# A change to a kernel

A Trainium2 kernel in raw Bass. Each change is traced through the code before it is run; then its result is given, and at the end why.

## The inputs

From the reference program:

~~~python
kernel_name = 'mk_decoder_preln_d1_seqx_r4_e64f81'
~~~

The reference program's inputs, by name, type and shape:

~~~text
x: float32 [8, 256, 512]
ctx_2048: float32 [8, 256, 512]
L0_attn_Wq: float32 [512, 512]
L0_attn_Wk: float32 [512, 128]
L0_attn_Wv: float32 [512, 128]
L0_attn_Wo: float32 [512, 512]
L0_xattn_ssm_kernel: float32 [32, 512]
L0_xattn_D: float32 [32]
L0_ffn_w_gate: float32 [2048, 512]
L0_ffn_w_up: float32 [2048, 512]
L0_ffn_w_down: float32 [512, 2048]
L0_ffn_subln_weight: float32 [2048]
~~~

## The kernel

This version passes the check below. Parts that the changes do not touch are left out, as marked.

~~~python
from contextlib import ExitStack
import concourse.bass as bass
from concourse import mybir
ALU = mybir.AluOpType
ACT = mybir.ActivationFunctionType
AX = mybir.AxisListType
BF16 = mybir.dt.bfloat16
F32 = mybir.dt.float32
F32R = mybir.dt.float32r
I32 = mybir.dt.int32
P = 128
B, T, C = 8, 256, 512
TT = T // P
CK = C // P
HKV, G, DH = 4, 4, 32
HQ = HKV * G
NV = TT * HKV
H2, HD = 32, 8
L = C
LB = L // P
PAIRS = HD * (HD + 1) // 2
WIDE = 64
CW = HD + HD // 2
# ... lines 24 to 30 left out
LN_EPS, RMS_EPS, SUB_EPS, Q_EPS = 1e-5, 1.1920929e-07, 1e-6, 1e-5
# ... lines 32 to 35 left out
        self.sem, self.per = sem, per
    def at(self, turn, n):
        return turn * self.per + n
def wait(eng, signal, turn, n):
    eng.wait_ge(signal.sem, signal.at(turn, n))
def apart(eng):
# ... lines 42 to 62 stand in the diff
    qx = sb("qx", [P, HKV, G * T])
    kparts = sb("kparts", [P, NV, 2, 2, DH])
# ... lines 65 to 83 stand in the diff
    s_sc, s_e, s_vo, s_den, s_pv = sig("s_sc", 16), sig("s_e", 16), sig("s_vo"), sig("s_den", 2), sig("s_pv", 2)
    s_rd, s_y, s_wo = sig("s_rd", 2), sig("s_y", 2), sig("s_wo", 2)
    s_sso, s_ve3, s_ro, s_x1 = sig("s_sso", 2), sig("s_ve3"), sig("s_ro"), sig("s_x1", 2)
    s_bn2, s_mv2, s_ve4, s_rs4, s_xn2 = sig("s_bn2", 2), sig("s_mv2", 2), sig("s_ve4"), sig("s_rs4"), sig("s_xn2", 2)
    s_q2t, s_q2e = sig("s_q2t", 2), sig("s_q2e", 2)
    d_ws = [sig("d_ws0"), sig("d_ws1")]
# ... lines 90 to 96 stand in the diff
        def spread_q(i):
            wait(sp, s_qhi, i, 2)
            wait(sp, s_qlo, i, 2)
            for kv in range(HKV):
                for row in range(4):
                    sp.dma_start(qx[row * DH:(row + 1) * DH, kv, :], qpart[row % 2][kv * DH:(kv + 1) * DH, :]
# ... lines 103 to 112 stand in the diff
        sp.dma_start(kp[:, P - 1:P - 1 + L], ssm).then_inc(d_k.sem, 16)
        sp.dma_start(dk[:], dskip.rearrange("(h o) -> h o", o=1)).then_inc(d_k.sem, 16)
        spread_q(0)
        sp.wait_ge(c_kp.sem, 1)
        sp.wait_ge(c_pad.sem, 2)
        sp.dma_start(krows[:, :], kp[:]).then_inc(d_kp.sem, 16)
        for r in range(2):
            sp.dma_start(wst[:, r, :].rearrange("p (b n) -> p b n", n=C),
                         wall[r * 4:(r + 1) * 4].rearrange("b p n -> p b n")).then_inc(d_ws[r].sem, 16)
        spread_q(1)
        with sp.Fori(2, B - 1) as i:
            spread_q(i)
            for r in range(2):
                wait(sp, s_abs, i - 2, r + 1)
                sp.dma_start(wst[:, r, :].rearrange("p (b n) -> p b n", n=C),
                             wall[bass.ds((i - 1) * 8 + r * 4, 4)].rearrange("b p n -> p b n")
                             ).then_inc(d_ws[r].sem, 16)
        spread_q(B - 1)
        sp.wait_ge(d_kp.sem, 16)
        for r in range(2):
            load_toeplitz(sp, m, krows, r, r)
        for r in range(2):
            load_context(sp, m, ctxt, r, r)
        for r in range(2):
            sp.wait_ge(m.s_kv.sem, r + 1)
# ... lines 138 to 157 stand in the diff
        def qk_transpose(i, after=True):
            wait(pe, s_klo, i, 1)
            for t in range(TT):
                wait(pe, s_qn, i, t + 1)
                if after:
                    wait(pe, s_q2e, i - 2, t + 1)
                for k in range(CK):
                    mm = pe.transpose(TB[:, t, k * P:(k + 1) * P], qn[:, t, k * P:(k + 1) * P], m.ident[:])
                mm.then_inc(s_qt.sem, 1)
            for kv in range(HKV):
                for t in range(TT):
                    mm = pe.transpose(MB[:, kv // 2, (kv % 2 * TT + t) * P:(kv % 2 * TT + t + 1) * P],
                                      kparts[:, t * HKV + kv, :, :, :].rearrange("p a b d -> p (a b d)"), m.ident[:])
                if kv % 2 == 1:
# ... lines 172 to 181 stand in the diff
                      qx[:, kv, gp * C:(gp + 1) * C].bitcast(F32R), start=True, stop=True).then_inc(s_sc.sem, 1)
        def q2_transpose(i, t, has_next=True):
            wait(pe, s_xn2, i, t + 1)
            if has_next:
                wait(pe, s_klo, i + 2, 1)
# ... lines 187 to 272 stand in the diff
        turn(B - 1, has_next=False)
        pe.wait_ge(m.d_toep[0].sem, 16)
        pe.wait_ge(m.s_kv.sem, 1)
        pe.wait_ge(c_mean.sem, 1)
        convolutions(pe, m, 0).then_inc(m.s_conv.sem, 1)
        for t in range(TT):
            wait(pe, s_q2e, B - 2, t + 1)
# ... lines 280 to 293 stand in the diff
            if not first:
                wait(act, s_vo, i - 1, 1)
# ... lines 296 to 303 stand in the diff
                act.copy(qpart[0].rearrange("p (g t) -> p g t", g=G)[:, :, t * P:(t + 1) * P].bitcast(F32R),
                         TB[:, t, :].rearrange("p (k t) -> p k t", k=CK)).then_inc(s_qhi.sem, 1)
            for h in range(2):
                wait(act, s_kt, i, h + 1)
                act.copy(kx[:, 2 * h:2 * h + 2, :].rearrange("p k t -> p (k t)").bitcast(F32R), MB[:, h, :]
                         ).then_inc(s_kx.sem, 1)
        def exponential(i, n):
            kv, s, gp = score(n)
            if n == 0:
                wait(act, s_ks, i, 1)
            wait(act, s_sc, i, n + 1)
            c = s * HKV + kv
            act.activation(pt[:, s, kv, gp * C:(gp + 1) * C], SB[:, n % 2, :],
                           ACT.Exp, scale=kscale[:, c:c + 1]).then_inc(s_e.sem, 1)
        def q2_out(i, t):
            wait(act, s_q2t, i, t + 1)
            act.copy(m.qo.rearrange("p l b n -> p l (b n)")[:, :, bass.ds(i * T + t * P, P)],
                     TB[:, t, :].rearrange("p (k t) -> p k t", k=CK)).then_inc(s_q2e.sem, 1)
        def project(i, has_prev):
            for t in range(TT):
                wait(act, s_wo, i, t + 1)
                if t == 0 and has_prev:
# ... lines 326 to 332 stand in the diff
                act.wait_ge(d_ws[r].sem, i * 16)
                act.activation(wst[:, r, :], wst[:, r, :], ACT.Abs,
# ... lines 335 to 374 stand in the diff
        for t in range(TT):
            q_square(1, t, bank=OB)
        turn(0, has_prev=False)
        with act.Fori(1, B - 2) as i:
            turn(i)
        turn(B - 2)
# ... lines 381 to 384 left out
    def _(dve):
        def row(i, t):
            return m.x[:, bass.ds(t * B + i, 1), :].rearrange("p o c -> p (o c)")
        def layer_norm_stats(i, stats, mv, ve, bn, agg, var):
            apart(dve)
            for t in range(TT):
                nc.vector.bn_stats(stats[:, t, :], row(i, t)).then_inc(bn.sem, 1)
            for t in range(TT):
                wait(dve, bn, i, t + 1)
                apart(dve)
# ... lines 395 to 408 stand in the diff
            nc.vector.tensor_tensor(kparts[:, :, 1, :, :].bitcast(F32R),
                                    TB[:, 0, 0:TT * P].rearrange("p (n d) -> p n d", d=DH)[:, :, None, :]
# ... lines 411 to 422 stand in the diff
            wait(dve, s_nr, i, 1)
            nc.vector.tensor_scalar(rqk[:].bitcast(I32), nt[:].bitcast(I32), -1.0, RSQRT_GUESS, ALU.mult, ALU.add
                                    ).then_inc(s_nr.sem, 1)
            for k in range(3):
                wait(dve, s_nr, i, 3 * k + 2)
                nc.vector.tensor_tensor(nt[:], rqk[:], rqk[:], ALU.mult).then_inc(s_nr.sem, 1)
                wait(dve, s_nr, i, 3 * k + 3)
                nc.vector.scalar_tensor_tensor(nt[:], nt[:], -0.5, ve2[:], ALU.mult, ALU.mult).then_inc(s_nr.sem, 1)
                wait(dve, s_nr, i, 3 * k + 4)
                nc.vector.scalar_tensor_tensor(rqk[:], nt[:], 1.5, rqk[:], ALU.add, ALU.mult).then_inc(s_nr.sem, 1)
        def q_normalise(i, bank=MB):
            wait(dve, s_nr, i, 11)
# ... lines 435 to 446 stand in the diff
                             for qp in (qpart[1], qpart[0]))
                wait(dve, s_qhi, i, t + 1)
                nc.vector.tensor_tensor(low.bitcast(F32R), TB[:, t, :].rearrange("p (k t) -> p k t", k=CK), high,
                                        ALU.subtract).then_inc(s_qlo.sem, 1)
# ... lines 451 to 461 stand in the diff
            nc.vector.tensor_scalar(ve3[:], sso[:], 1.0 / C, RMS_EPS, ALU.mult, ALU.add).then_inc(s_ve3.sem, 1)
            wait(dve, s_ro, i, 1)
            for t in range(TT):
                nc.vector.scalar_tensor_tensor(row(i, t), OB[:, t, :], ro[:, t:t + 1], row(i, t),
                                               ALU.mult, ALU.add).then_inc(s_x1.sem, 1)
            wait(dve, s_x1, i, 2)
            layer_norm_stats(i, stats2, mv2, ve4, s_bn2, s_mv2, s_ve4)
            wait(dve, s_rs4, i, 1)
            for t in range(TT):
                nc.vector.tensor_scalar(xn2[:, t, :], row(i, t), mv2[:, t, 0:1], rs4[:, t:t + 1],
                                        ALU.subtract, ALU.mult).then_inc(s_xn2.sem, 1)
        def weight_sums():
            dve.wait_ge(s_abs.sem, WCH)
            nc.vector.tensor_reduce(wsum[:], m.wabs.rearrange("p (w k) -> p w k", w=3), AX.X, ALU.add
                                    ).then_inc(c_sum.sem, 1)
        def weight_means():
            dve.wait_ge(c_tot.sem, 1)
            nc.vector.tensor_scalar(m.wmean[:], MB[:, 0, 0:3], 1.0 / (FF * C), Q_EPS, ALU.mult, ALU.max
                                    ).then_inc(c_mean.sem, 1)
            dve.wait_ge(c_mean.sem, 1)
# ... lines 482 to 507 stand in the diff
        nc.vector.memset(half[:], -0.5).then_inc(c_half.sem, 1)
        nc.vector.memset(m.ones[:], 1.0).then_inc(c_ones.sem, 1)
        nc.vector.memset(m.magic[:, 0:1], MAGIC).then_inc(c_ones.sem, 1)
# ... lines 511 to 532 stand in the diff
        def power(out, var, signal_in, signal_out, i):
            wait(pool, signal_in, i, 1)
            nc.gpsimd.tensor_tensor(out[:], var[:], half[:], ALU.pow).then_inc(signal_out.sem, 1)
        def values(i, first=False):
# ... lines 537 to 551 stand in the diff
                                pattern=[[-1, P]], channel_multiplier=1).then_inc(c_ident.sem, 1)
# ... lines 553 to 568 stand in the diff
    eng.dma_start(m.ctx[r].rearrange("p n d -> p (n d)"), ctxt[bass.ds(h, 1)].rearrange("o p n -> (o p) n")
                  ).then_inc(m.d_ctx[r].sem, 16)
def window(t, at, *dims):
    return bass.AP(t.tensor, t.offset + at, [t.ap[0], *[list(d) for d in dims]])
def context_products(nc, m, r, first):
    c, kv = m.ctx[r][:], m.kv[r].rearrange("p l (b s) -> p (l b) s", s=PAIRS)
# ... lines 575 to 578 left out
    if first == 0:
        whole.then_inc(m.s_sq.sem, 1)
    return nc.gpsimd.tensor_tensor(kv[:, :, HD * HD // 2:PAIRS], c[:, :, 0:HD // 2], c[:, :, HD // 2:HD], ALU.mult)
def convolutions(pe, m, r):
    for lb in range(LB):
        for d in range(lb + 1):
            mm = pe.matmul(m.ps[:, LB * r + lb, :].rearrange("p (b s) -> p b s", s=WIDE)[:, :, 0:PAIRS],
# ... lines 586 to 589 left out
def convolve(nc, ctx, m, ctxt, wall, krows):
    def sb(name, shape, dt=F32):
        return ctx.enter_context(nc.sbuf_tensor(name, shape, dt))
    def sig(name, per=1):
        return Signal(ctx.enter_context(nc.semaphore(name)), per)
    NB = LB * B
    wst = m.wst
    wt = m.wt.rearrange("p a (b n) -> p (a b) n", n=C)
    qo = m.qo.rearrange("p l b n -> p (l b) n")
# ... lines 599 to 603 left out
    s_sq = m.s_sq
# ... lines 605 to 607 left out
    def sums(r):
        return m.ps[:, LB * r:LB * (r + 1), :].rearrange("p l (b s) -> p (l b) s", s=WIDE)
    def multiply(dve, h, r):
# ... lines 611 to 616 left out
        nc.vector.tensor_tensor(z[r][:, :, :, H].rearrange("p n (a j) -> p n a j", j=H),
                                y[:, :, H * HD:PAIRS][:, :, None, :].broadcast_to([P, NB, 2, H]),
                                window(q, H, (2 * HD, NB), (H, 2), (1, H)), ALU.mult).then_inc(s_z1.sem, 1)
    def add_up(dve, h, r):
# ... lines 621 to 623 left out
        nc.vector.tensor_reduce(qo[:, :, bass.ds(h * HD, HD)], z[r][:], AX.X, ALU.add).then_inc(s_red.sem, 1)
# ... lines 625 to 632 left out
        def weights(i, s, first=False):
# ... lines 634 to 652 left out
        def multiply_shifted(h, r, first=False):
# ... lines 654 to 661 left out
        def turn(i, r, first=False):
            h = 2 * i + r
            pool.wait_ge(m.s_conv.sem, h - 1)
            pool.wait_ge(m.d_ctx[r].sem, 16 * (i + 1))
            context_products(nc, m, r, 1).then_inc(m.s_kv.sem, 1)
            multiply_shifted(h - 2, r, first)
# ... lines 668 to 686 left out
        def empty(h, r, first=False):
# ... lines 688 to 697 left out
        def double(h, r, first=False):
# ... lines 699 to 713 left out
        def turn(i, first=False):
            for r in range(2):
                empty(2 * i + r, r, first)
                squares(2 * i + r + 2, r, i + 2)
                ternary(i, 2 * r)
                double(2 * i + r + 2, r)
                if r == 0:
                    ternary(i, 1)
        for r in range(2):
            double(r, r, first=True)
        turn(0, first=True)
# ... lines 725 to 740 left out
def ffn(nc, ctx, m, g, out, multiply, add_up):
    def sb(name, shape, dt=F32):
        return ctx.enter_context(nc.sbuf_tensor(name, shape, dt))
    def two(name, shape, dt=F32):
        return [sb(f"{name}{r}", shape, dt) for r in range(2)]
    def sig(name, per=1):
        return Signal(ctx.enter_context(nc.semaphore("f_" + name)), per)
    IC = FF // C
    FK = FF // P
    gate_w, up_w = m.wt[:, 0:4, :], m.wt[:, 4:8, :]
    down_w = m.wt[:, 8:12, :].rearrange("p a (b n) -> p (a b) n", n=C)
    qo = m.qo.rearrange("p l b n -> p l (b n)")
# ... lines 753 to 758 left out
    st, mv, ve, rs = sb("st", [P, 6]), sb("mv3", [P, 2]), sb("ve", [P, 1]), sb("rs", [P, 1])
    xn, xq32, xq = sb("xn3", [P, C]), sb("xq32", [P, C]), two("xq", [P, C], BF16)
# ... lines 761 to 775 left out
    GB, UB, TB, NB, DB = m.ps[:, 0:2, :], m.ps[:, 2:4, :], m.ps[:, 4, :], m.ps[:, 5:7, :], m.ps[:, 7, :]
# ... lines 777 to 779 left out
    d_g, c_ident, c_half, c_w3 = (sig(n) for n in ("g_in", "ident", "half", "w3"))
    s_turned, s_x2, s_bn, s_mv, s_ve, s_rs, s_xn = (sig(n) for n in (
# ... lines 782 to 793 left out
        turn(0, 0, after=False, last=False)
        turn(1, 1, last=False)
        turn(2, 0, stored=False)
        turn(3, 1, stored=False)
# ... lines 798 to 835 left out
    def tensor(pe):
        def turn_conv_part(t, part=conv_part, bank=TB):
# ... lines 838 to 840 left out
            for k in range(LB):
                mm = pe.transpose(bank[:, k * P:(k + 1) * P], part[:, k, :], m.ident[:])
            mm.then_inc(s_turned.sem, 1)
        def turn_rows(t, r, bank=tbb, behind=True):
# ... lines 845 to 850 left out
        def turn_act(t, r, first=False):
# ... lines 852 to 854 left out
            for k in range(FK):
                mm = pe.transpose(nbb[:, k * P:(k + 1) * P], act8[r][:, k * P:(k + 1) * P], identb[:])
            mm.then_inc(s_a8t.sem, 1)
        def down(t, first=False):
# ... lines 859 to 862 left out
            for k in range(FK):
                if k % (FK // 2) == 0:
                    wait(pe, s_a8e, t, k // (FK // 2) + 1)
                mm = pe.matmul(DB, act8t[:, k, :], down_w[:, k, :], start=(k == 0), stop=(k == FK - 1))
            mm.then_inc(s_dn.sem, 1)
        def turn(t, r, after=True, last=True, rows=True, more=True, stored=True, pair=None):
            wait(pe, s_xqe, t, 1)
            for n in range(IC):
                if n >= 2:
                    wait(pe, s_a, t, n - 1)
                elif after:
                    wait(pe, s_a, t - 1, n + 3)
                for bank, wt, s in ((GB, gate_w, s_g), (UB, up_w, s_u)):
                    for k in range(CK):
                        mm = pe.matmul(bank[:, n % 2, :], xqt[r][:, k, :], wt[:, k, n * C:(n + 1) * C],
                                       start=(k == 0), stop=(k == CK - 1))
                    mm.then_inc(s.sem, 1)
                if n == 0 and rows:
                    turn_conv_part(t + 2)
                if n == 1 and last:
                    turn_act(t - 2, r, first=not stored and r == 0)
                if n == 2 and more:
                    turn_rows(t + 1, 1 - r, behind=rows)
            if last:
                down(t - 2, first=not stored and r == 0)
# ... lines 888 to 904 left out
        def square(t, n, after=True):
# ... lines 906 to 912 left out
        def rows_out(t, r, bank=tbb):
# ... lines 914 to 918 left out
        def turn(t, r, after=True, last=True, rows=True, more=True, stored=True, pair=None):
            relu(t, 0)
            relu(t, 1)
            square(t, 0, after)
            relu(t, 2)
            square(t, 1)
            if more:
                rows_out(t + 1, 1 - r)
            relu(t, 3)
            square(t, 2)
            if after:
                quantise(t - 1, 1 - r)
            square(t, 3)
# ... lines 932 to 934 left out
    def vector(dve):
        def row(t):
            return m.x[:, bass.ds(t, 1), :].rearrange("p o c -> p (o c)")
        def rows_x2(t, bank=TB):
# ... lines 939 to 948 left out
        def rows_var(t):
            wait(dve, s_mv, t, 1)
            nc.vector.tensor_scalar(ve[:], mv[:, 1:2], LN_EPS, None, ALU.add).then_inc(s_ve.sem, 1)
# ... lines 952 to 974 left out
        def chunk(t, n, after=True):
# ... lines 976 to 1020 left out
        def turn(t, r, after=True, last=True, rows=True, more=True, stored=True, pair=None):
            chunk(t, 0, after)
            if not after:
                rows_norm(t + 1)
                rows_greatest(t + 1)
                rows_scale(t + 1)
            if rows:
                rows_x2(t + 2)
            if after:
                greatest(t - 1, 3, 1 - r)
            if rows:
                rows_stats(t + 2)
            chunk(t, 1, after)
            if not after:
                rows_int(t + 1, 1 - r)
            if after:
                scale(t - 1, 1 - r)
            if rows:
                rows_mean(t + 2)
            if last:
                act_out(t - 2, 0)
            if after:
                scale_b(t - 1, 1 - r)
            if rows:
                rows_var(t + 2)
            greatest(t, 0, r)
            chunk(t, 2)
            if last:
                act_out(t - 2, 1)
            greatest(t, 1, r)
            if rows:
                rows_norm(t + 2)
            chunk(t, 3)
            if rows:
                rows_greatest(t + 2)
                rows_scale(t + 2)
            greatest(t, 2, r)
            if rows:
                rows_int(t + 2, r)
            if last:
                final(t - 2, r, pair - 1 if stored else None)
# ... lines 1062 to 1093 left out
    def gpsimd(pool):
        def power(out, var, ready, done, t):
            wait(pool, ready, t, 1)
            nc.gpsimd.tensor_tensor(out[:], var[:], half[:], ALU.pow).then_inc(done.sem, 1)
# ... lines 1098 to 1101 left out
        def integers(t, r):
            wait(pool, s_a32, t, 1)
            apart(pool)
            nc.gpsimd.tensor_scalar(act8[r][:], act32, 1.0, -MAGIC, ALU.mult, ALU.add).then_inc(s_a8.sem, 1)
        def turn(t, r, after=True, last=True, rows=True, more=True, stored=True, pair=None):
            weigh(t, 0, r)
            if after:
                power(r4, var, s_var, s_r4, t - 1)
            weigh(t, 1, r)
            if rows:
                power(rs, ve, s_ve, s_rs, t + 2)
            weigh(t, 2, r)
            weigh(t, 3, r)
            if after:
                integers(t - 1, 1 - r)
        nc.gpsimd.memset(identb[:], 0.0).then_inc(c_ident.sem, 1)
        pool.wait_ge(c_ident.sem, 1)
        nc.gpsimd.affine_select(out=identb[:], in_=identb[:], compare_op=ALU.not_equal, fill=1.0, base=0,
                                pattern=[[-1, P]], channel_multiplier=1).then_inc(c_ident.sem, 1)
        pool.wait_ge(c_half.sem, 1)
        power(rs, ve, s_ve, s_rs, 0)
        power(rs, ve, s_ve, s_rs, 1)
        pool.wait_ge(d_g.sem, 16)
        schedule(turn, pool.Fori)
        power(r4, var, s_var, s_r4, NT - 1)
        integers(NT - 1, 1)
# ... lines 1128 to 1134 stand in the diff
            return ctx.enter_context(nc.sbuf_tensor(name, shape, dt))
        m = Memory()
        m.x = sb("x_all", [P, NT, C])
        m.qo = sb("qo", [P, LB, B, T])
        m.big = sb("big", [P, 8192])[:]
        m.ident, m.ones = sb("ident", [P, P]), sb("ones", [P, P])
        m.magic = sb("magic", [P, 2])
        m.wabs, m.wscale, m.wmean = sb("wabs", [P, WCH]), sb("wscale", [P, PIECES]), sb("wmean", [P, 3])
        m.ps = ctx.enter_context(nc.psum_tensor("ps", [P, 8, 512], F32))
        m.toep = [sb(f"toep{r}", [P, L]) for r in range(2)]
        m.kv = [sb(f"kv{r}", [P, LB, B * PAIRS]) for r in range(2)]
        m.ctx = [sb(f"ctx{r}", [P, LB * B, CW]) for r in range(2)]
        m.d_ctx = [Signal(ctx.enter_context(nc.semaphore(f"d_ctx{r}")), 16) for r in range(2)]
        m.d_toep = [Signal(ctx.enter_context(nc.semaphore(f"d_toep{r}")), 16) for r in range(2)]
# ... lines 1149 to 1155 stand in the diff
            nc, ctx, m, ctxt, wall, krows)
        ffn_sync, ffn_tensor, ffn_scalar, ffn_vector, ffn_gpsimd = ffn(nc, ctx, m, g, out, multiply, add_up)
        block = ctx.enter_context(nc.Block())
        @block.sync
# ... lines 1160 to 1178 left out
def kernel(**inputs):
# ... lines 1180 to 1183 left out
    wq = f["L0_attn_Wq"].reshape(C, HKV, G, DH).transpose(0, 2, 1, 3).reshape(C, C)
    wo = f["L0_attn_Wo"].reshape(HKV, G, DH, C).transpose(1, 0, 2, 3).reshape(C, C)
    ctxt = f["ctx_2048"].transpose(2, 0, 1).reshape(LB, P, B, T)[:, ::-1].transpose(1, 0, 2, 3)
    ctxt = ctxt.reshape(P, LB * B, H2, HD).transpose(2, 0, 1, 3)
    ctxt = np.concatenate([ctxt, ctxt[..., 0:CW - HD]], -1).reshape(H2, P, LB * B * CW)
    wall = np.concatenate([
# ... lines 1190 to 1196 stand in the diff
    nc = bacc.Bacc("TRN2", target_bir_lowering=False, num_devices=1)
    aps = [nc.dram_tensor(f"in_{k}", v.shape, mybir.dt.from_np(v.dtype), kind="ExternalInput").ap()
           for k, v in arrays.items()]
    out = nc.dram_tensor("out_y", (B, T, C), F32, kind="ExternalOutput").ap()
    decoder_layer(nc, *aps, out)
    r = run_bass_kernel_spmd(nc, [{f"in_{k}": v for k, v in arrays.items()}], core_ids=[0])
    return r.results[0]["out_y"]
~~~

## The check

Each version is built for the chip and then run in the instruction-level simulator with its race detector on. The run must end, and the outputs must be finite and agree with the reference within bounds. A version can fail by a data race, a semaphore race, a deadlock, NaN or inf, wrong values, a read of memory that it has not written, or a refusal by the build. The simulator fills memory that was never written with NaN and refuses most reads of bytes that still belong to an earlier tile.

## Change 1, to the kernel above

~~~diff
--- before.py
+++ after.py
@@ -42,21 +42,21 @@
     eng.nop(nofuse=True)
 def spread(ap, n):
     return ap[:, :, None].broadcast_to([ap.shape[0], ap.shape[1], n])
-def attention(nc, ctx, m, x, ctxt, wq, wv, wo, ssm, dskip, wall, krows):
+def attention(nc, ctx, m, x, xt, ctxt, wq, wv, wo, ssm, dskip, wall, krows):
     def sb(name, shape, dt=F32):
         return ctx.enter_context(nc.sbuf_tensor(name, shape, dt))
     def sig(name, per=1):
         return Signal(ctx.enter_context(nc.semaphore(name)), per)
-    NH = NV + TT * HQ
+    NH = HKV + HQ
     wq_s, wv_s, wo_s = sb("wq_s", [P, CK, C]), sb("wv_s", [P, CK, P]), sb("wo_s", [P, CK, C])
     stats, mv = sb("stats", [P, TT, 6]), sb("mv", [P, TT, 2])
+    ev1 = sb("ev1", [P, TT])
     stats2, mv2 = sb("stats2", [P, TT, 6]), sb("mv2", [P, TT, 2])
     ve1, rs1, ve4, rs4 = (sb(n, [P, TT]) for n in ("ve1", "rs1", "ve4", "rs4"))
     sso, ve3, ro = (sb(n, [P, TT]) for n in ("sso", "ve3", "ro"))
-    xn, xt = sb("xn", [P, TT, C]), sb("xt", [P, CK, T])
     xn2 = sb("xn2", [P, TT, C])
-    sq = sb("sq", [P, NH * DH])
-    ssq, ve2, rqk, nt = (sb(n, [P, NH]) for n in ("ssq", "ve2", "rqk", "nt"))
+    sq = sb("sq", [P, TT, NH * DH])
+    ssq, ve2, rqk, nt = (sb(n, [P, TT, NH]) for n in ("ssq", "ve2", "rqk", "nt"))
     kscale = sb("kscale", [P, NV])
     qn, vn = sb("qn", [P, TT, C]), sb("vn", [P, TT, P])
     qpart = [m.kv[r].rearrange("p l n -> p (l n)")[:, 0:G * T] for r in range(2)]
@@ -65,19 +65,23 @@
     kx = sb("kx", [P, HKV, T])
     vo = sb("vo", [P, TT, P])
     pt = m.big.rearrange("p (s k n) -> p s k n", s=TT, k=HKV)
+    pts = sb("pts", [P, 6, C])
     yt = sb("yt", [P, G, T])
-    osq = sb("osq", [P, C])
+    osq = sq[:, 0, 0:C]
     half = sb("half", [P, TT])
     wsum, wrec = sb("wsum", [P, 3]), sb("wrec", [P, 3])
     kp, dk = sb("kp", [H2, KROW]), sb("dk", [H2, 1])
     wst = m.wst
     SB, MB, OB, TB = m.ps[:, 0:2, :], m.ps[:, 2:4, :], m.ps[:, 4:6, :], m.ps[:, 6:8, :]
+    value_bank, weight_bank = (OB[:, 0, :], SB[:, 1, :]), (OB[:, 1, :], SB[:, 0, :])
     d_wv, d_wq, d_wo, d_x0, d_x1, d_x = (sig(n) for n in ("d_wv", "d_wq", "d_wo", "d_x0", "d_x1", "d_x"))
+    d_xt0, d_xt1, d_xt = (sig(n) for n in ("d_xt0", "d_xt1", "d_xt"))
+    c_wqsum, c_wvsum, c_wq, c_wv = (sig(n) for n in ("c_wqsum", "c_wvsum", "c_wq", "c_wv"))
     d_k, d_kp = sig("d_k"), sig("d_kp")
     d_qx = [sig(f"d_qx{kv}", 4 * 16) for kv in range(HKV)]
     c_ident, c_half, c_ones, c_pad, c_kp = (sig(n) for n in ("c_ident", "c_half", "c_ones", "c_pad", "c_kp"))
-    s_bn1, s_mv1, s_ve1, s_rs1, s_xn = sig("s_bn1", 2), sig("s_mv1", 2), sig("s_ve1"), sig("s_rs1"), sig("s_xn", 2)
-    s_xt, s_xte, s_q, s_v = sig("s_xt", 2), sig("s_xte", 2), sig("s_q", 2), sig("s_v")
+    s_bn1, s_mv1, s_ve1, s_ev1, s_rs1 = sig("s_bn1", 2), sig("s_mv1", 2), sig("s_ve1"), sig("s_ev1"), sig("s_rs1")
+    s_q, s_v, s_ps = sig("s_q", 2), sig("s_v"), sig("s_ps", 2 * HKV)
     s_sq, s_vn, s_khi, s_klo = sig("s_sq", 3), sig("s_vn"), sig("s_khi"), sig("s_klo")
     s_ssq, s_ve2, s_nr, s_qn, s_ks = sig("s_ssq", 2), sig("s_ve2"), sig("s_nr", 11), sig("s_qn", 2), sig("s_ks")
     s_qt, s_qhi, s_qlo, s_kt, s_kx = sig("s_qt", 2), sig("s_qhi", 2), sig("s_qlo", 2), sig("s_kt", 2), sig("s_kx", 2)
@@ -90,7 +94,7 @@
     s_abs = sig("s_abs", 2)
     c_sum, c_tot, c_mean, c_scale = (sig(n) for n in ("c_sum", "c_tot", "c_mean", "c_scale"))
     def score(n):
-        return n // 4, n // 2 % 2, n % 2
+        return n // 2 % HKV, n % 2, n // (2 * HKV)
     block = ctx.enter_context(nc.Block())
     @block.sync
     def _(sp):
@@ -103,10 +107,14 @@
                                  ).then_inc(d_qx[kv].sem, 16)
         x_in = x.rearrange("b (t p) c -> p b t c", p=P)
         x_all = m.x.rearrange("p (t b) c -> p b t c", t=TT)
-        sp.dma_start(x_all[:, 0], x_in[:, 0]).then_inc(d_x0.sem, 16)
         sp.dma_start(wv_s[:], wv.rearrange("(k p) n -> p k n", p=P)).then_inc(d_wv.sem, 16)
         sp.dma_start(wq_s[:], wq.rearrange("(k p) n -> p k n", p=P)).then_inc(d_wq.sem, 16)
+        sp.dma_start(m.qo[:, :, 0, :], xt[0]).then_inc(d_xt0.sem, 16)
+        sp.dma_start(x_all[:, 0], x_in[:, 0]).then_inc(d_x0.sem, 16)
+        sp.dma_start(m.qo[:, :, 1, :], xt[1]).then_inc(d_xt1.sem, 16)
         sp.dma_start(x_all[:, 1], x_in[:, 1]).then_inc(d_x1.sem, 16)
+        for b in range(2, B):
+            sp.dma_start(m.qo[:, :, b, :], xt[b]).then_inc(d_xt.sem, 16)
         for t in range(TT):
             sp.dma_start(x_all[:, 2:, t], x_in[:, 2:, t]).then_inc(d_x.sem, 16)
         sp.dma_start(wo_s[:], wo.rearrange("(k p) n -> p k n", p=P)).then_inc(d_wo.sem, 16)
@@ -138,20 +146,23 @@
             load_context(sp, m, ctxt, 2 + r, r)
     @block.tensor
     def _(pe):
-        def x_transpose(i, t):
-            wait(pe, s_xn, i, t + 1)
+        def rows(i, t, k):
+            return m.qo[:, k, bass.ds(i, 1), t * P:(t + 1) * P].rearrange("p o t -> p (o t)")
+        def column_sums(bank, w, done):
             for k in range(CK):
-                mm = pe.transpose(TB[:, t, k * P:(k + 1) * P], xn[:, t, k * P:(k + 1) * P], m.ident[:])
-            mm.then_inc(s_xt.sem, 1)
-        def v(i, t):
-            wait(pe, s_xte, i, t + 1)
+                mm = pe.matmul(bank, m.ones[:], w[:, k, :], start=(k == 0), stop=(k == CK - 1))
+            mm.then_inc(done.sem, 1)
+        def v(i, t, first=False):
+            if t == 0 and not first:
+                wait(pe, s_qhi, i - 1, 1)
+                wait(pe, s_qlo, i - 1, 1)
             for k in range(CK):
-                mm = pe.matmul(TB[:, 0, t * P:(t + 1) * P], xt[:, k, t * P:(t + 1) * P], wv_s[:, k, :],
+                mm = pe.matmul(TB[:, 0, t * P:(t + 1) * P], rows(i, t, k), wv_s[:, k, :],
                                start=(k == 0), stop=(k == CK - 1))
             if t == TT - 1:
                 mm.then_inc(s_v.sem, 1)
         def q(i, t, k, bank=MB):
-            mm = pe.matmul(bank[:, t, :], xt[:, k, t * P:(t + 1) * P], wq_s[:, k, :],
+            mm = pe.matmul(bank[:, t, :], rows(i, t, k), wq_s[:, k, :],
                            start=(k == 0), stop=(k == CK - 1))
             if k == CK - 1:
                 mm.then_inc(s_q.sem, 1)
@@ -172,10 +183,10 @@
                     mm.then_inc(s_kt.sem, 1)
         def scores(i, n):
             kv, s, gp = score(n)
-            if n % 4 == 0:
+            if n < 2 * HKV and s == 0:
                 wait(pe, d_qx[kv], i, 4 * 16)
-            if n % 8 == 0:
-                wait(pe, s_kx, i, n // 8 + 1)
+            if n in (0, HKV):
+                wait(pe, s_kx, i, kv // 2 + 1)
             if n >= 2:
                 wait(pe, s_e, i, n - 1)
             pe.matmul(SB[:, n % 2, :], kx[:, kv, s * P:(s + 1) * P].bitcast(F32R),
@@ -187,86 +198,95 @@
             for k in range(CK):
                 mm = pe.transpose(TB[:, t, k * P:(k + 1) * P], xn2[:, t, k * P:(k + 1) * P], m.ident[:])
             mm.then_inc(s_q2t.sem, 1)
-        def sum_weights(i):
-            for gp in range(2):
-                for s in range(TT):
-                    for kv in range(HKV):
-                        if s == 0 and kv == 0:
-                            wait(pe, s_e, i, 15 + gp)
-                        mm = pe.matmul(SB[kv * DH:(kv + 1) * DH, gp, :], m.ones[:, 0:DH],
-                                       pt[:, s, kv, gp * C:(gp + 1) * C], start=(s == 0), stop=(s == TT - 1))
-                mm.then_inc(s_den.sem, 1)
-        def sum_values(i):
-            wait(pe, s_vo, i, 1)
-            for gp in range(2):
-                for s in range(TT):
-                    for kv in range(HKV):
-                        mm = pe.matmul(OB[kv * DH:(kv + 1) * DH, gp, :], vo[:, s, kv * DH:(kv + 1) * DH],
-                                       pt[:, s, kv, gp * C:(gp + 1) * C], start=(s == 0), stop=(s == TT - 1))
+        def sum_weights(i, gp, has_prev):
+            wait(pe, s_ps, i, HKV * (gp + 1))
+            if gp == 0 and has_prev:
+                wait(pe, s_x1, i - 1, 2)
+            for kv in range(HKV):
+                mm = pe.matmul(weight_bank[gp][kv * DH:(kv + 1) * DH, :], m.ones[:, 0:DH], pts[:, (gp * HKV + kv) % 6, :],
+                               start=True, stop=True)
+            mm.then_inc(s_den.sem, 1)
+        def sum_values(i, gp, s, has_prev):
+            if s == 0:
+                wait(pe, s_e, i, 2 * HKV * (gp + 1))
+            if s == 0 and gp == 0:
+                wait(pe, s_vo, i, 1)
+                if has_prev:
+                    wait(pe, s_x1, i - 1, 1)
+                else:
+                    wait(pe, s_qn, i + 1, 2)
+            for kv in range(HKV):
+                mm = pe.matmul(value_bank[gp][kv * DH:(kv + 1) * DH, :], vo[:, s, kv * DH:(kv + 1) * DH],
+                               pt[:, s, kv, gp * C:(gp + 1) * C], start=(s == 0), stop=(s == TT - 1))
+            if s == TT - 1:
                 mm.then_inc(s_pv.sem, 1)
         def project(i, first):
             if first:
                 pe.wait_ge(d_wo.sem, 16)
-            for t in range(TT):
-                for k in range(CK):
-                    if t == 0 and k % 2 == 0:
-                        wait(pe, s_y, i, k // 2 + 1)
-                    mm = pe.matmul(OB[:, t, :], yt[:, k, t * P:(t + 1) * P], wo_s[:, k, :],
-                                   start=(k == 0), stop=(k == CK - 1))
-                mm.then_inc(s_wo.sem, 1)
+            for gp in range(2):
+                wait(pe, s_y, i, gp + 1)
+                for t in range(TT):
+                    for k in (2 * gp, 2 * gp + 1):
+                        mm = pe.matmul(OB[:, t, :], yt[:, k, t * P:(t + 1) * P], wo_s[:, k, :],
+                                       start=(k == 0), stop=(k == CK - 1))
+                    if gp == 1:
+                        mm.then_inc(s_wo.sem, 1)
         def turn(i, has_prev=True, has_next=True):
             makes_next = has_prev and has_next
+            if makes_next:
+                for t in range(TT):
+                    v(i + 1, t)
             scores(i, 0)
             scores(i, 1)
-            for t in range(TT):
-                if makes_next:
-                    x_transpose(i + 1, t)
-                scores(i, 2 + t)
-            for t in range(TT):
-                if makes_next:
-                    v(i + 1, t)
-                scores(i, 4 + t)
             for n in range(TT * CK):
                 if makes_next:
                     q(i + 1, n // CK, n % CK)
-                scores(i, 6 + n)
-            for t in range(TT):
-                scores(i, 14 + t)
-            sum_weights(i)
+                scores(i, 2 + n)
+            scores(i, 10)
+            sum_values(i, 0, 0, has_prev)
+            scores(i, 11)
+            sum_values(i, 0, 1, has_prev)
+            scores(i, 12)
+            scores(i, 13)
+            sum_weights(i, 0, has_prev)
+            scores(i, 14)
+            scores(i, 15)
+            for s in range(TT):
+                sum_values(i, 1, s, has_prev)
+            sum_weights(i, 1, has_prev)
             for t in range(TT):
                 if has_prev:
                     q2_transpose(i - 1, t, has_next)
-            if not has_prev:
-                wait(pe, s_qn, i + 1, 2)
-            sum_values(i)
             if has_next:
                 qk_transpose(i + 1, after=has_prev)
             else:
                 pe.wait_ge(c_sum.sem, 1)
                 pe.matmul(MB[:, 0, 0:3], m.ones[:], wsum[:], start=True, stop=True).then_inc(c_tot.sem, 1)
             project(i, not has_prev)
-        pe.wait_ge(c_ident.sem, 2)
+        pe.wait_ge(c_ones.sem, 1)
+        pe.wait_ge(d_wv.sem, 16)
+        column_sums(SB[:, 1, 0:P], wv_s, c_wvsum)
+        pe.wait_ge(d_wq.sem, 16)
+        column_sums(SB[:, 0, :], wq_s, c_wqsum)
+        pe.wait_ge(d_xt0.sem, 16)
+        pe.wait_ge(c_wv.sem, 1)
         for t in range(TT):
-            x_transpose(0, t)
-        pe.wait_ge(d_wv.sem, 16)
-        for t in range(TT):
-            v(0, t)
-        pe.wait_ge(d_wq.sem, 16)
+            v(0, t, first=True)
         for n in range(TT * CK):
+            if n < CK:
+                pe.wait_ge(c_wq.sem, n + 1)
             q(0, n // CK, n % CK)
-        wait(pe, s_klo, 0, 1)
-        for t in range(TT):
-            x_transpose(1, t)
-        wait(pe, s_xte, 1, 2)
+        pe.wait_ge(d_xt1.sem, 16)
         for k in range(CK):
             q(1, 0, k, bank=OB)
+        pe.wait_ge(c_ident.sem, 2)
         qk_transpose(0, after=False)
         for k in range(CK):
             q(1, 1, k, bank=OB)
-        wait(pe, s_qlo, 0, 2)
         for t in range(TT):
             v(1, t)
         turn(0, has_prev=False)
+        pe.wait_ge(d_xt.sem, (B - 2) * 16)
         with pe.Fori(1, B - 2) as i:
             turn(i)
         turn(B - 2)
@@ -280,14 +300,10 @@
             q2_transpose(B - 1, t, has_next=False)
     @block.scalar
     def _(act):
-        def x_out(i, t):
-            wait(act, s_xt, i, t + 1)
-            act.copy(xt[:, :, t * P:(t + 1) * P], TB[:, t, :].rearrange("p (k t) -> p k t", k=CK)
-                     ).then_inc(s_xte.sem, 1)
         def v_out(i, first=False):
             v = TB[:, 0, 0:TT * P]
             wait(act, s_v, i, 1)
-            act.activation(sq[:, 0:TT * P], v, ACT.Square).then_inc(s_sq.sem, 1)
+            act.activation(sq[:, :, 0:P], v.rearrange("p (t n) -> p t n", t=TT), ACT.Square).then_inc(s_sq.sem, 1)
             act.copy(kparts[:, :, 0, :, :].bitcast(F32R),
                      v.rearrange("p (n d) -> p n d", d=DH)[:, :, None, :].broadcast_to([P, NV, 2, DH])
                      ).then_inc(s_khi.sem, 1)
@@ -296,8 +312,7 @@
             act.copy(vn.rearrange("p t n -> p (t n)"), v).then_inc(s_vn.sem, 1)
         def q_square(i, t, bank=MB):
             wait(act, s_q, i, t + 1)
-            act.activation(sq[:, TT * P + t * C:TT * P + (t + 1) * C], bank[:, t, :], ACT.Square
-                           ).then_inc(s_sq.sem, 1)
+            act.activation(sq[:, t, P:P + C], bank[:, t, :], ACT.Square).then_inc(s_sq.sem, 1)
         def qk_out(i):
             for t in range(TT):
                 wait(act, s_qt, i, t + 1)
@@ -326,7 +341,7 @@
                     wait(act, s_sso, i - 1, 2)
                 elif t == 1:
                     wait(act, s_sso, i, 1)
-                act.activation(osq[:], OB[:, t, :], ACT.Square, accum_out=sso[:, t:t + 1]
+                act.activation(osq, OB[:, t, :], ACT.Square, accum_out=sso[:, t:t + 1]
                                ).then_inc(s_sso.sem, 1)
         def weight_sums(i):
             for r in range(2):
@@ -335,40 +350,29 @@
                                accum_out=m.wabs[:, bass.ds((i - 1) * 2 + r, 1)]).then_inc(s_abs.sem, 1)
         def turn(i, has_prev=True, has_next=True):
             makes_next = has_prev and has_next
-            exponential(i, 0)
-            exponential(i, 1)
-            for t in range(TT):
-                if makes_next:
-                    x_out(i + 1, t)
-                exponential(i, 2 + t)
-            exponential(i, 4)
             if makes_next:
                 v_out(i + 1)
-            for n in range(5, 10):
+            for n in range(6):
                 exponential(i, n)
             if makes_next:
                 q_square(i + 1, 0)
-            for n in range(10, 13):
+            for n in range(6, 10):
                 exponential(i, n)
             if makes_next:
                 q_square(i + 1, 1)
-            for n in range(13, 16):
+            for n in range(10, 16):
                 exponential(i, n)
+            if has_next and has_prev:
+                weight_sums(i)
             for t in range(TT):
                 if has_prev:
                     q2_out(i - 1, t)
             if has_next:
-                if has_prev:
-                    weight_sums(i)
                 qk_out(i + 1)
             project(i, has_prev)
-        for t in range(TT):
-            x_out(0, t)
         v_out(0, first=True)
         for t in range(TT):
             q_square(0, t)
-        for t in range(TT):
-            x_out(1, t)
         qk_out(0)
         wait(act, s_ssq, 0, 2)
         v_out(1)
@@ -395,14 +399,14 @@
                 nc.vector.bn_aggr(mv[:, t, :], stats[:, t, :]).then_inc(agg.sem, 1)
             wait(dve, agg, i, 2)
             nc.vector.tensor_scalar(ve[:], mv[:, :, 1], LN_EPS, None, ALU.add).then_inc(var.sem, 1)
-        def rows_in(i, first=False):
+        def rows_var(i, first=False):
+            if not first:
+                wait(dve, s_rs1, i - 1, 1)
             layer_norm_stats(i, stats, mv, ve1, s_bn1, s_mv1, s_ve1)
-            wait(dve, s_rs1, i, 1)
-            for t in range(TT):
-                if not first:
-                    wait(dve, s_xt, i - 1, t + 1)
-                nc.vector.tensor_scalar(xn[:, t, :], row(i, t), mv[:, t, 0:1], rs1[:, t:t + 1],
-                                        ALU.subtract, ALU.mult).then_inc(s_xn.sem, 1)
+            nc.vector.tensor_scalar(ev1[:], mv[:, :, 1], LN_EPS, RMS_EPS, ALU.add, ALU.mult).then_inc(s_ev1.sem, 1)
+        def centre(w, sums, summed, done):
+            dve.wait_ge(summed.sem, 1)
+            nc.vector.scalar_tensor_tensor(w, sums, -1.0 / C, w, ALU.mult, ALU.add).then_inc(done.sem, 1)
         def k_low(i):
             wait(dve, s_khi, i, 1)
             wait(dve, s_vn, i, 1)
@@ -411,12 +415,14 @@
                                     .broadcast_to([P, NV, 2, DH]),
                                     kparts[:, :, 0, :, :], ALU.subtract).then_inc(s_klo.sem, 1)
         def qk_norms(i):
-            for part, (lo, hi) in enumerate(((0, NV + HQ), (NV + HQ, NH))):
-                wait(dve, s_sq, i, part + 2)
-                nc.vector.tensor_reduce(ssq[:, lo:hi], sq[:, lo * DH:hi * DH].rearrange("p (n d) -> p n d", d=DH),
+            for t in range(TT):
+                wait(dve, s_sq, i, t + 2)
+                nc.vector.tensor_reduce(ssq[:, t, :], sq[:, t, :].rearrange("p (n d) -> p n d", d=DH),
                                         AX.X, ALU.add).then_inc(s_ssq.sem, 1)
             wait(dve, s_ssq, i, 2)
-            nc.vector.tensor_scalar(ve2[:], ssq[:], 1.0 / DH, RMS_EPS, ALU.mult, ALU.add).then_inc(s_ve2.sem, 1)
+            wait(dve, s_ev1, i, 1)
+            nc.vector.scalar_tensor_tensor(ve2[:], ssq[:], 1.0 / DH, spread(ev1[:], NH), ALU.mult, ALU.add
+                                           ).then_inc(s_ve2.sem, 1)
             wait(dve, s_ve2, i, 1)
             nc.vector.tensor_scalar(nt[:].bitcast(I32), ve2[:].bitcast(I32), 1, None, ALU.logical_shift_right
                                     ).then_inc(s_nr.sem, 1)
@@ -435,12 +441,12 @@
             for t in range(TT):
                 nc.vector.tensor_tensor(qn[:, t, :].rearrange("p (h d) -> p h d", d=DH),
                                         bank[:, t, :].rearrange("p (h d) -> p h d", d=DH),
-                                        spread(rqk[:, NV + t * HQ:NV + (t + 1) * HQ], DH), ALU.mult
+                                        spread(rqk[:, t, HKV:NH], DH), ALU.mult
                                         ).then_inc(s_qn.sem, 1)
         def k_scales(i, first=False):
             if not first:
                 wait(dve, s_e, i - 1, 16)
-            nc.vector.tensor_scalar(kscale[:], rqk[:, 0:NV], 1.0, None, ALU.mult).then_inc(s_ks.sem, 1)
+            nc.vector.tensor_scalar(kscale.rearrange("p (t k) -> p t k", t=TT), rqk[:, :, 0:HKV], 1.0, None, ALU.mult).then_inc(s_ks.sem, 1)
         def q_low(i):
             for t in range(TT):
                 low, high = (qp.rearrange("p (g t) -> p g t", g=G)[:, :, t * P:(t + 1) * P]
@@ -451,11 +457,11 @@
         y = yt.rearrange("p g t -> p (g t)")
         def invert_sums(i, gp):
             wait(dve, s_den, i, gp + 1)
-            nc.vector.reciprocal(y[:, gp * C:(gp + 1) * C], SB[:, gp, :]).then_inc(s_rd.sem, 1)
+            nc.vector.reciprocal(y[:, gp * C:(gp + 1) * C], weight_bank[gp]).then_inc(s_rd.sem, 1)
         def outputs(i, gp):
             wait(dve, s_pv, i, gp + 1)
             wait(dve, s_rd, i, gp + 1)
-            nc.vector.tensor_tensor(y[:, gp * C:(gp + 1) * C], OB[:, gp, :], y[:, gp * C:(gp + 1) * C], ALU.mult
+            nc.vector.tensor_tensor(y[:, gp * C:(gp + 1) * C], value_bank[gp], y[:, gp * C:(gp + 1) * C], ALU.mult
                                     ).then_inc(s_y.sem, 1)
         def residual(i):
             wait(dve, s_sso, i, 2)
@@ -482,26 +488,20 @@
             nc.vector.reciprocal(wrec[:], m.wmean[:]).then_inc(c_scale.sem, 1)
             dve.wait_ge(c_scale.sem, 1)
             nc.vector.tensor_copy(m.wscale.rearrange("p (w k) -> p w k", w=3), spread(wrec[:], PIECES // 3))
-        def turn(i, has_prev=True, has_next=True, rows=True):
+        def turn(i, has_prev=True, has_next=True):
             if has_next:
                 k_low(i + 1)
-                if rows:
-                    rows_in(i + 2)
+                rows_var(i + 1)
                 qk_norms(i + 1)
-                if not has_prev:
-                    q_normalise(i + 1, bank=OB)
+                q_normalise(i + 1, bank=MB if has_prev else OB)
             else:
                 weight_sums()
-            invert_sums(i, 0)
-            if has_next:
-                if has_prev:
-                    q_normalise(i + 1)
-                k_scales(i + 1)
-            outputs(i, 0)
-            invert_sums(i, 1)
-            outputs(i, 1)
+            for gp in range(2):
+                invert_sums(i, gp)
+                outputs(i, gp)
             if has_next:
                 q_low(i + 1)
+                k_scales(i + 1)
             else:
                 weight_means()
             residual(i)
@@ -511,22 +511,24 @@
         nc.vector.memset(m.magic[:, 1:2], -MAGIC).then_inc(c_ones.sem, 1)
         nc.vector.memset(kp[:, 0:P - 1], 0.0).then_inc(c_pad.sem, 1)
         nc.vector.memset(kp[:, P - 1 + L:KROW], 0.0).then_inc(c_pad.sem, 1)
+        centre(wv_s[:], SB[:, 1:2, 0:P].broadcast_to([P, CK, P]), c_wvsum, c_wv)
+        for k in range(CK):
+            centre(wq_s[:, k, :], SB[:, 0, :], c_wqsum, c_wq)
         dve.wait_ge(d_x0.sem, 16)
-        rows_in(0, first=True)
+        rows_var(0, first=True)
         k_low(0)
-        dve.wait_ge(d_x1.sem, 16)
-        rows_in(1)
         qk_norms(0)
         q_normalise(0)
         k_scales(0, first=True)
         q_low(0)
-        dve.wait_ge(d_x.sem, TT * 16)
+        dve.wait_ge(d_x1.sem, 16)
         dve.wait_ge(d_k.sem, 32)
         nc.vector.tensor_tensor(kp[:, P - 1:P], kp[:, P - 1:P], dk[:], ALU.add).then_inc(c_kp.sem, 1)
         turn(0, has_prev=False)
+        dve.wait_ge(d_x.sem, TT * 16)
         with dve.Fori(1, B - 2) as i:
             turn(i)
-        turn(B - 2, rows=False)
+        turn(B - 2)
         turn(B - 1, has_next=False)
     @block.gpsimd
     def _(pool):
@@ -537,15 +539,30 @@
             wait(pool, s_vn, i, 1)
             if not first:
                 wait(pool, s_pv, i - 1, 2)
+            wait(pool, s_rs1, i, 1)
             apart(pool)
-            nc.gpsimd.tensor_copy(vo[:], vn[:]).then_inc(s_vo.sem, 1)
-        def turn(i, has_next=True, rows=True):
-            if rows:
-                power(rs1, ve1, s_ve1, s_rs1, i + 2)
+            nc.gpsimd.tensor_tensor(vo[:], vn[:], spread(rs1[:], P), ALU.mult).then_inc(s_vo.sem, 1)
+        def add_weights(i, n, has_prev):
+            gp, kv = n // HKV, n % HKV
+            wait(pool, s_e, i, 2 * (n + 1))
+            if n == 6:
+                wait(pool, s_den, i, 1)
+            elif n == 0 and has_prev:
+                wait(pool, s_den, i - 1, 2)
+            nc.gpsimd.tensor_tensor(pts[:, n % 6, :], pt[:, 0, kv, gp * C:(gp + 1) * C],
+                                    pt[:, 1, kv, gp * C:(gp + 1) * C], ALU.add).then_inc(s_ps.sem, 1)
+        def turn(i, has_prev=True, has_next=True):
+            if has_prev:
+                power(ro, ve3, s_ve3, s_ro, i - 1)
+            for n in range(2):
+                add_weights(i, n, has_prev)
+            if has_prev:
+                power(rs4, ve4, s_ve4, s_rs4, i - 1)
+            for n in range(2, 2 * HKV):
+                add_weights(i, n, has_prev)
             if has_next:
+                power(rs1, ve1, s_ve1, s_rs1, i + 1)
                 values(i + 1)
-            power(ro, ve3, s_ve3, s_ro, i)
-            power(rs4, ve4, s_ve4, s_rs4, i)
         nc.gpsimd.memset(m.ident[:], 0.0).then_inc(c_ident.sem, 1)
         pool.wait_ge(c_ident.sem, 1)
         nc.gpsimd.affine_select(out=m.ident[:], in_=m.ident[:], compare_op=ALU.not_equal, fill=1.0, base=0,
@@ -553,16 +570,17 @@
         pool.wait_ge(c_half.sem, 1)
         power(rs1, ve1, s_ve1, s_rs1, 0)
         values(0, first=True)
-        power(rs1, ve1, s_ve1, s_rs1, 1)
-        turn(0)
+        turn(0, has_prev=False)
         with pool.Fori(1, B - 2) as i:
             turn(i)
-        turn(B - 2, rows=False)
+        turn(B - 2)
+        turn(B - 1, has_next=False)
         wait(pool, s_sc, B - 1, 16)
         for r in range(2):
             pool.wait_ge(m.d_ctx[r].sem, 16)
             context_products(nc, m, r, 0).then_inc(m.s_kv.sem, 1)
-        turn(B - 1, has_next=False, rows=False)
+        power(ro, ve3, s_ve3, s_ro, B - 1)
+        power(rs4, ve4, s_ve4, s_rs4, B - 1)
 def load_toeplitz(eng, m, krows, h, r):
     eng.dma_start(m.toep[r][:], bass.AP(krows.tensor, h * KROW, [[1, P], [1, L]])).then_inc(m.d_toep[r].sem, 16)
 def load_context(eng, m, ctxt, h, r):
@@ -1128,7 +1146,7 @@
     return sync, tensor, scalar, vector, gpsimd
 class Memory:
     pass
-def decoder_layer(nc, x, ctxt, wq, wv, wo, ssm, dskip, wall, g, out):
+def decoder_layer(nc, x, xt, ctxt, wq, wv, wo, ssm, dskip, wall, g, out):
     krows = nc.dram_tensor("krows", (H2, KROW), F32, kind="Internal").ap()
     with ExitStack() as ctx:
         def sb(name, shape, dt=F32):
@@ -1149,7 +1167,7 @@
         m.s_kv, m.s_sq, m.s_conv = (Signal(ctx.enter_context(nc.semaphore(n)), 1) for n in ("s_kv", "s_csq", "s_conv"))
         with ExitStack() as stage:
             m.wst = stage.enter_context(nc.sbuf_tensor("wst", [P, 2, FF], F32))
-            attention(nc, stage, m, x, ctxt, wq, wv, wo, ssm, dskip, wall, krows)
+            attention(nc, stage, m, x, xt, ctxt, wq, wv, wo, ssm, dskip, wall, krows)
         m.wt = sb("wt", [P, WCH, FF], BF16)
         m.wst = sb("wst2", [P, 4, C])
         conv_sync, conv_tensor, conv_scalar, conv_vector, conv_gpsimd, multiply, add_up = convolve(
@@ -1190,7 +1208,8 @@
         f["L0_ffn_w_gate"].T.reshape(4, P, FF), f["L0_ffn_w_up"].T.reshape(4, P, FF),
         f["L0_ffn_w_down"].T.reshape(4, 4, P, C).transpose(0, 2, 1, 3).reshape(4, P, FF)])
     wall = wall.reshape(WCH, P, FF // C, C).transpose(0, 2, 1, 3).reshape(PIECES, P, C)
-    arrays = {"x": f["x"], "ctxt": ctxt, "wq": wq, "wv": f["L0_attn_Wv"], "wo": wo,
+    xt = f["x"].transpose(0, 2, 1).reshape(B, CK, P, T).transpose(0, 2, 1, 3)
+    arrays = {"x": f["x"], "xt": xt, "ctxt": ctxt, "wq": wq, "wv": f["L0_attn_Wv"], "wo": wo,
               "ssm": f["L0_xattn_ssm_kernel"], "dskip": f["L0_xattn_D"], "wall": wall,
               "g": f["L0_ffn_subln_weight"]}
     arrays = {k: np.ascontiguousarray(v) for k, v in arrays.items()}
~~~

### Trace

1. Hunks in order.
 - Allocations: `xn`, `xt` and the separate `osq` go. `ev1`, `pts` [P,6,C] and `sq` [P,TT,NH*DH] with NH = 20 arrive. `osq = sq[:, 0, 0:C]`.
 - Banks: `value_bank` is OB0/SB1, `weight_bank` is OB1/SB0. New signals are d_xt*, c_w*, s_ev1 and s_ps (8 per turn).
 - `score(n)`: kv = n//2%4, s = n%2, gp = n//8.
 - SP: x transposed is loaded into `m.qo`.
 - PE: `rows`, `column_sums`, a new `v` wait, the score waits, per-gp sums, `project` in two halves, a new turn order.
 - ACT: `x_out` goes, `v_out` opens the turn, `osq` is written by `project`.
 - DVE: `rows_var`, `centre`, the eps term, a new turn order.
 - Pool: `vo` is scaled by rs1; `add_weights`; powers moved to the next turn.
 - Host: `xt` is added.

2. Arithmetic. `centre` gives w - colsum/C, so x·w' = (x-mean)·w. The ones matmul sums 128 rows in each of 4 k-steps, which is 512 = C. For q and k, the rms of rs1·raw plus eps, divided through by rs1², is ms_raw + eps·(var+LN_EPS). This is what `ev1` holds. V needs rs1 itself, and `spread(rs1[:], P)` supplies it. `xt` has shape (B,P,CK,T), and `m.qo[:, :, b, :]` is [P,4,T]. The numbers agree.

3. Space in bytes per partition. Attention:
 - weights 18432; stats, mv, ev1 and small ones 192; xn2 4096; sq 5120; ssq group and kscale 672
 - qn+vn 5120; qx 16384; kparts 4096; kx 4096; vo 1024; pts 12288; yt 4096; half and sums 32
 - kp about 2560 (KROW is in left-out lines); dk 4; wst 16384 with FF = 2048

 That is about 94600. Memory: three of 32768, ident and ones 1024, small ones 260, toep 4096, kv 9216, ctx 3072, together 115972. The total is about 210570 against about 208 KiB. It fits by about 2 KB, if no left-out line adds a large buffer.

4. Does `m.qo` serve two uses safely? Turn i reads slot i+1 and `q2_out(i-1)` writes slot i-1. The first overwrite, slot 0 in turn 1, follows `s_q2t`, which PE raises after its d_xt0, d_xt1 and d_xt waits. Slot 0 was read in the prologue, so this closes.

5. Start. `column_sums` uses SB1 and SB0. `v` waits c_wv 1 and `q` waits c_wq 1 to 4, so SB is read before scores(0). c_ones ≥ 1 is met by the `ones` memset, first of three increments on one engine. The broadcast PSUM operand of `centre` is a single PSUM input, which is legal on VectorE.

6. Banks in a middle turn i.
 - sum_values gp 0 writes OB0 after s_x1(i-1,1) and s_e 8. sum_weights 0 writes OB1 after s_x1(i-1,2). In turn 0, `wait(pe, s_qn, i + 1, 2)` covers both banks.
 - sum_values gp 1 writes SB1 after s_e 16, and sum_weights 1 writes SB0 after it.
 - project's first half overwrites OB0 and OB1 after s_y 1, and outputs(0) follows the reciprocal through s_rd.
 - scores(i+1,0) reaches SB0 after s_y 2 in project.
 - v(i+1) overwrites TB0 after s_qhi(i,1) and s_qlo(i,1). TB1 in q2_transpose follows xn2(i-1), which DVE makes after q_low(i).
 - q(i+1) on MB0 follows s_kx 1 (scores 0); on MB1, n = 4 comes after scores(4), which waits s_kx 2.

7. `pts`: n = 0..7 uses slots 0..5,0,1. n = 6 waits s_den(i,1), so slots 0 and 1 have been read; n = 0 of the next turn waits s_den(i-1,2). add_weights n needs s_e 2(n+1), which covers both s of that kv. pt is overwritten only after s_sc(i+1,1), which PE issues behind its s_ps 8 wait.

8. Pool progress. Turn i waits ve3(i-1) and ve4(i-1), both from DVE turn i-1, whose residual needs ro from Pool turn i. No cycle: DVE residual(i-1) depends on Pool's `power` calls for ro and rs4 in turn i, and neither what Pool did before them nor the two add_weights between them needs residual(i-1). The last powers follow context_products, which needs s_sc(B-1,16) and d_ctx. No hang appears. rs1 is overwritten in turn i after s_den(i,1), behind PE's s_vo(i) wait.

9. DVE. `ev1` rewritten in rows_var(i+1) follows qk_norms(i), which waited s_ve2. `mv` rewriting follows the s_ev1 wait. kscale(i+1) waits s_e(i,16).

10. `osq` now shares bytes with `sq`: bytes 0..2047 of the 5120. Are the DVE reads safe? project(i) waits s_wo, from s_y(i), and DVE issues outputs(i) after qk_norms(i+1), whose s_ssq it waited. That direction closes.

11. What of the next write on ACT? project(i) at t = 1 writes all of `osq` and raises s_sso to (i,2). ACT's next instruction is in turn i+1: `v_out(i+2)`, which after `wait(act, s_v, i, 1)` writes `sq[:, :, 0:P]`, including osq's first 128 columns. Does s_v(i+2) carry s_sso(i,2)? PE's v(i+2) waits s_qhi(i+1,1), from qk_out before project(i), and s_qlo(i+1,1). DVE issues q_low(i+1) before residual(i), where s_sso(i,2) is waited for. So neither carries it. For i = 0: sso reaches 2 with no waiter between project(0) and v_out(2). q_square(i+2,0), on sq[:,0,128:640], waits only s_q; the exponentials before it wait s_sc and s_ks(i+1), and k_scales(i+1) also precedes residual(i).

12. Does ACT's own queue order the two writes? The Trainium skill gives ACT a strict FIFO, yet says back-to-back ACTIVATEs overlap by about 93 ns. That an instruction is issued then does not show that the one before it has completed. The kernel itself orders this buffer: `wait(act, s_sso, i - 1, 2)` at t = 0 and `wait(act, s_sso, i, 1)` at t = 1 stand between successive osq writes, whose sso columns differ. Those waits guard only osq against osq. The new alias adds writers of sq with no such wait. This one stays open.

13. Weighing. Arithmetic, banks, slots and progress close; space closes narrowly. The open place is the write-after-write between `osq` of project(i), t = 1, and `sq` in v_out(i+2), first met between turns 0 and 1. No semaphore chain joins them on any schedule. The forecast is a data race; the doubt is whether the detector accepts ACT's program order.

Verdict before the run: it fails with a data race (chance of passing: 35 in 100).

### Result

The version was refused by the build.

~~~text
AssertionError: a register-held lhsT / LDWEIGHTS address is not supported with float32 operands
  line 147, in attention: @block.tensor
  line 291, in _: turn(i)
  line 238, in turn: v(i + 1, t)
  line 160, in v: mm = pe.matmul(TB[:, 0, t * P:(t + 1) * P], rows(i, t, k), wv_s[:, k, :],
~~~

## Trying a fix

The message refuses a float32 stationary operand whose address is held in a register. Its lines lead from `turn(i)` through `v(i + 1, t)` to the matmul whose lhsT is `rows(i, t, k)`. That slice is `m.qo[:, k, bass.ds(i, 1), ...]`, and inside `pe.Fori(1, B - 2)` the index is a loop register. Change 1 set this off by replacing the fixed `xt` with slots of `m.qo`; `q` has the same operand. The prologue's `rows` calls pass, since their indices are integers. One repair is to supply fixed addresses to both functions. Copying each slot into a fixed [P, CK, T] buffer needs 4096 bytes per partition, against about 2 KB left by step 3. Unrolling the five middle turns on PE alone fixes every address and keeps the loaded x.

~~~diff
--- before.py
+++ after.py
@@ -288,5 +288,5 @@
         turn(0, has_prev=False)
         pe.wait_ge(d_xt.sem, (B - 2) * 16)
-        with pe.Fori(1, B - 2) as i:
+        for i in range(1, B - 2):
             turn(i)
         turn(B - 2)
~~~

With B = 8 the indices 1 to 5 become integers, so `v` and `q` both get fixed addresses; order, counts and buffers stay the same, and only PE's program grows. The scalar, vector and gpsimd blocks have not yet been built. The main risk is the alias of step 11: `project(i)` and `v_out(i + 2)` write shared bytes of `sq` with no completion wait between them. A data race there is slightly likelier than a pass. Chance of passing: 42 in 100.

The patched version failed with a data race.

~~~text
RaceCondition: Single-core race (core 0)
WRITE(sq) without proper synchronization with prior op WRITE(sq) which is Activation instruction #36, but this WRITE is only synchronized with Activation instructions through #35.
Prior Instruction I-1318 : ACT Activation wait:S[s_sso]>=1 out=[dt.float32@sq_set:[[1280, 128], [1, 512]], dt.float32@sso_set+1:[[2, 128], [1, 1]]] in=[dt.float32@ps_set+2560:[[4096, 128], [1, 512]], 0, 1, 0] func=ActivationFunctionType.Square  update:S[s_sso]++1
Current Instruction I-1327 : ACT Activation wait:S[s_v]>=R[Activation_tmp_1324] out=[dt.float32@sq_set:[[1280, 128], [640, 2], [1, 128]]] in=[dt.float32@ps_set+3072:[[4096, 128], [1, 256]], 0, 1, 0] func=ActivationFunctionType.Square  update:S[s_sq]++1
~~~

### A second try, on top of the first

The first try's fault is gone: the run now reaches the simulator, and the alias of step 11, hidden by the refusal, shows. The prior write is I-1318, `project(0)` at t = 1, Activation instruction 36, which fills the 512 columns of `osq` and raises `s_sso`. The current write is I-1327, the Square in `v_out(2)`, over 128 columns of each half of `sq`. It waits on `s_v`, and its ordering reaches only instruction 35. Change 1's `osq = sq[:, 0, 0:C]` set this off. A repair must make ACT wait for `s_sso` at (i - 1, 2) before `v_out(i + 1)`. Placed there, one wait also covers `q_square(i + 1, 0)`, which shares columns 128 to 511. A separate `osq` would cost 2048 bytes and undo the sharing.

~~~diff
--- before.py
+++ after.py
@@ -352,4 +352,5 @@
             makes_next = has_prev and has_next
             if makes_next:
+                wait(act, s_sso, i - 1, 2)
                 v_out(i + 1)
             for n in range(6):
~~~

ACT issued both counted increments itself in `project(i - 1)`, so the wait adds no dependence on another engine's later work and cannot close a cycle. Middle turns start at i = 1, so the count is at least 2. The opposite direction already closes through `s_ssq` and `s_y`. The run stopped between turns 0 and 1, so a later race in the middle turns or at the hand-over to the convolution may still be hidden; a pass is likelier. Chance of passing: 74 in 100.

The patched version passed the check.

The run confirms that the added wait closes the reported write-after-write, and the check found no later fault; it was not run on a chip. The patch cures the fault and keeps the shared `osq`. It gives up issuing `v_out(i + 1)` before the last Square of `project(i - 1)` has completed. "A repair must make ACT wait" is too strong: an explicit drain on ACT in the wait's place would also order the two writes.

## Why change 1 failed

The deciding rule, that a float32 lhsT needs a fixed address, comes from the message alone. Before the change, lhsT was `xt[:, k, t * P:(t + 1) * P]`, a fixed buffer with Python indices. For the second fault, the rule is that two ACT writes of the same bytes need a completion wait between them, direct or through the waits of other engines, or an explicit drain; program order did not satisfy the detector. Before, `osq` was a buffer of its own.

On a chip. The build refuses this version, so no program exists and nothing reaches a chip.

The trace in hindsight. Step 1 listed `rows`, but no later step tested it as an operand. Step 4 asked only whether `m.qo` could serve two uses, and step 5 judged operand legality only for `centre`. It was assumed that a register-indexed slice such as `bass.ds(i, 1)` may feed lhsT as freely as `bass.ds(i * T + t * P, P)` addresses the output of `q2_out`. Step 13 listed what closes without naming operand legality and ranked a race first, although a build refusal comes before any run.

The race of steps 11 and 12 was real for the check: once the refusal was mended, the detector reported it at the place the trace had named. That settles the doubt in step 13: the detector does not take ACT's program order as enough for two writes. The space total of step 3, about 210570 against about 208 KiB, recounts correctly from the printed shapes; `KROW` stands in left-out lines, so the margin of about 2 KB by which the first try rules out a copy rests on them.

To carry over. When a change replaces a fixed float32 matmul operand by a slice indexed with a hardware loop variable, check that lhsT still has a static address; constant calls in a prologue do not exercise that.
